# A change to a kernel

A Trainium2 kernel in raw Bass. Each change is traced through the code before it is run; then its result is given, and at the end why.

## The inputs

The reference program's inputs, by name, type and shape:

~~~text
x: float32 [64, 64, 1024]
cond_128: float32 [64, 128]
fside_S_0: float32 [64]
L0_cond_W0: float32 [128, 128]
L0_cond_b0: float32 [128]
L0_cond_W1: float32 [128, 128]
L0_cond_b1: float32 [128]
L0_cond_W2: float32 [128, 8]
L0_cond_b2: float32 [8]
L0_cond_weight: float32 [8, 64, 64, 1]
L0_cond_bias_k: float32 [8, 64]
L0_ffn_weight: float32 [1024, 1024]
L0_ffn_bias: float32 [1024]
L1_cond_weight: float32 [64, 16, 9]
L1_cond_c_weight: float32 [64, 128]
L1_ffn_W_q: int32 [1024, 1024]
L1_ffn_scale: float16 [1024, 8]
L1_ffn_zero: float16 [1024, 8]
L1_ffn_bias: float16 [1024]
~~~

## The kernel

This version passes the check below. Parts that the changes do not touch are left out, as marked.

~~~python
import concourse.bass as bass
from concourse import mybir
from contextlib import ExitStack
def adaln_ffn_kernel(nc, x, cond, fside, cw0, cb0, cw1, cb1, cw2, cb2, cwk, cbk,
                     f0w, f0b, convw, ctxw, f1q, f1s, f1z, f1b, out):
    fp32, bf16, fp16 = mybir.dt.float32, mybir.dt.bfloat16, mybir.dt.float16
    i32, i16 = mybir.dt.int32, mybir.dt.int16
    ALU, ACT, AX = mybir.AluOpType, mybir.ActivationFunctionType, mybir.AxisListType
    B, C, L = x.shape
    P = 128
    T = B * C // P
    NB = P // C
    K = cwk.shape[0]
    D = cond.shape[1]
    CG, TAPS = convw.shape[1], convw.shape[2]
    G = C // CG
    R8 = P // CG
    S = L // R8
    PAD = TAPS // 2
    KT = L // P
    NG = f1s.shape[1]
    H = 512
    Q4 = H // 2
    BG = NB * G
    SW = S + 2
    FP8_MAX, FP8_STEP = 448.0, 2.0 ** 20
    FP8_LEAST = 1.5 * 2.0 ** -6 * FP8_STEP
    assert (T, KT, R8, S, BG, D, L) == (32, 8, 8, 128, 8, P, 2 * H)
    x_t = x.rearrange("(t b) c l -> t (b c) l", b=NB)
    out_t = out.rearrange("(t b) c l -> t (b c) l", b=NB)
    ctx = ExitStack()
    with ctx:
        def sb(name, shape, dt):
            return ctx.enter_context(nc.sbuf_tensor(name, shape, dt))
        def sem(name):
            return ctx.enter_context(nc.semaphore(name))
        split_d = nc.dram_tensor("split_rows", (2, P, R8 * SW * 2), fp16, kind="Internal").ap()
        Y = sb("Y", [P, T * L], fp32)
        f0T = sb("f0T", [P, KT, L], bf16)
        f1T = sb("f1T", [P, KT, L], fp16)
        work = sb("work", [P, 9232], fp32)
        fixed = sb("fixed", [P, L], fp32)
        small = sb("small", [P, L], fp16)
        taps16 = sb("taps16", [P, 2, 2, G, R8, CG], fp16)
        consts = sb("consts", [P, 176], fp32)
        ident = sb("ident", [P, P], fp32)
        stat = sb("stat", [P, 48], fp32)
        def slot(n, k=1):
            return Y[:, n * L:(n + k) * L]
        def slot_dyn(t):
            return Y[:, bass.ds(t * L, L)]
        def mix_src(h, par, b):
            rows = pair[h][par * C:(par + 1) * C, :]
            return rows.rearrange("p (m c t b) -> p b t c m", m=2, c=KC // 2, t=T)[:, b]
        def mix_dst(h, par, b):
            rows = mixw[b * C:(b + 1) * C, :, b * C:(b + 1) * C]
            return rows.rearrange("p t (h c m o) -> p h o t c m", h=2, c=KC // 2, m=2)[:, h, par]
        def held(eng, value):
            return value if isinstance(value, int) else eng.snap(value)
        def w0c(r):
            return fixed[:, (r % 2) * H:(r % 2 + 1) * H].bitcast(bf16)
        def w1i(n):
            return (slot(16 + n) if n < 5 else work[:, (n * L):(n + 1) * L]).bitcast(i32)
        def last_raw(h):
            return work[:, (5 + h) * L + H:(6 + h) * L]
        def w1c(n):
            at = (8 * L, 7 * L, W0_SLOT, W0_SLOT, W0_SLOT + 1, 8 * L, 5 * L, 6 * L)[n]
            words = slot(at)[:, n % 2 * H:(n % 2 + 1) * H] if 2 <= n < 5 else work[:, at:at + H]
            return words.bitcast(fp16)
        mixw = work[:, 0:T * P].rearrange("p (t m) -> p t m", t=T)
        KC = P // K
        KF = C * C // KC
        KR = K * KC
        wkf = work[0:KR, 5 * L:5 * L + KF]
        attM = work[0:KR, 6 * L:6 * L + KC * B].rearrange("p (c b) -> p c b", c=KC)
        idle_rows = f1T[:, 0, 0:H]
        wide_taps = f0T[:, 0, 0:CG * R8 * 4].bitcast(fp32).rearrange("p (c j) -> p c j", c=CG)
        tapsf = slot(21)
        taps_rows = slot(22).rearrange("p (w c r) -> p w c r", w=R8, c=CG)
        mlp = slot(23)
        W0_SLOT = 24
        w0f = slot(W0_SLOT, 8).rearrange("p (r l) -> p r l", r=R8)
        wz = [work[:, 4096 + n * H:4096 + (n + 1) * H].bitcast(bf16) for n in range(2)]
        mw0, mw1 = mlp[:, 0:128], mlp[:, 128:256]
        emb, ctw = mlp[0:B, 256:384], mlp[:, 384:512]
        embT, ctwT = mlp[:, 512:576], mlp[:, 576:704]
        h0T, h1T = mlp[:, 704:768], mlp[:, 768:832]
        mw2 = mlp[:, 832:840]
        attR = mlp[0:B, 840:840 + KR]
        own_c = mlp[0:KR, 996:996 + KC]
        rowb = mlp[0:1, 976:984]
        mb0, mb1 = (f0T[0:1, R8 - 2, n * 2 * P:(n + 1) * 2 * P].bitcast(fp32) for n in range(2))
        ex = mlp[0:B, 986:994]
        fcol = mlp[:, 994:995]
        convraw = work[:, 9088:9088 + CG * TAPS].rearrange("p (c k) -> p c k", c=CG)
        mbk2 = f0T[0:KR, R8 - 1, 0:2 * P].bitcast(fp32)
        zs = small[:, 7 * P:8 * P]
        zero_of = lambda n: zs[:, n:KT * NG:KT]
        scale_of = lambda n: zs[:, KT * NG + n:2 * KT * NG:KT]
        zst = f0T[0:KT, 4:6, :].bitcast(fp16)
        expo = [work[:, n * H:(n + 1) * H].bitcast(bf16) for n in range(2)]
        qn = [work[:, L + n * H:L + (n + 1) * H].bitcast(bf16) for n in range(2)]
        qT = [work[:, 2 * L + n * H:2 * L + (n + 1) * H].bitcast(bf16).rearrange("p (k m) -> p k m", k=KT)
              for n in range(2)]
        wsum = work[:, 3 * L:4 * L]
        o = 4 * L
        split = work[:, o:o + R8 * SW].bitcast(fp16).rearrange("p (r s e) -> p r s e", r=R8, e=2)
        o += R8 * SW
        skewed = work[:, o - R8 * SW:o + 2].bitcast(fp16).rearrange("p (u q) -> p u q", u=2)[:, :, 0:R8 * SW]\
            .rearrange("p u (r s e) -> p u r s e", r=R8 // 2, e=2)
        convin = work[:, o:o + BG * SW].bitcast(fp16).rearrange("p (g s e) -> p g s e", g=BG, e=2)
        o += BG * SW
        y1s = [work[:, o + n * L:o + (n + 1) * L].bitcast(fp16).rearrange("p (e k m) -> p e k m", e=2, k=KT)
               for n in range(2)]
        NS = 3 * TAPS
        NC = NS + 2
        shifted = work[0:NC, o:o + L]
        b1_row = work[0:1, o + L:o + L + H].bitcast(fp16)
        b1_wide = fixed[0:1, :]
        assert o + 2 * L <= 8704
        ctxcol = consts[:, 0:T]
        window = consts[:, 32:32 + 2 * R8]
        windowp = consts[:, 48:72].bitcast(fp16).rearrange("p (u e) -> p e u", e=3)
        windowc = consts[:, 48:72].bitcast(fp16)
        tapcols = consts[:, 84:84 + 2 * NC]
        tapsum, tapsum2 = tapcols[:, 0:NS:3], tapcols[:, 1:NS:3]
        combT = work[0:NC, 8704:8704 + 2 * P]
        aggcol = consts[:, 144:144 + T]
        beside = [[(0, 1), (1, 1)], [(2, 1)]]
        cycle_groups = [[(3, 2), (5, 2)], [(7, 2), (9, 2)], [(11, 2), (13, 2)], [(15, 2), (17, 2)], [(19, 2), (21, 2)],
                        [(23, 2), (25, 1)], [(26, 2), (28, 1)], [(29, 2), (31, 0), (31, 1)]]
        groups = [g for c in beside + cycle_groups for g in c]
        NGRP = len(groups)
        amax_t = stat[:, 0:NGRP]
        part_max, w_part = stat[:, 40:41], stat[:, 33:34]
        w_rows = stat[:, 20:20 + R8]
        x_inv, w_inv = stat[:, 36:37], stat[:, 37:38]
        x_mul, w_mul = stat[:, 38:39], stat[:, 39:40]
        acc_neg = stat[:, 42:43]
        x_wide = consts[:, 80:81]
        nmax, rsum, rinv = stat[0:B, 43:44], stat[0:B, 44:45], stat[0:B, 45:46]
        gelu_probe = stat[:, 41:42]
        w_all, x_all = stat[0:1, 46:47], stat[0:1, 47:48]
        ones = work[0:1, 8960:8960 + P]
        ident_b = small[:, 0:P].bitcast(bf16)
        ident_h = small[:, P:2 * P]
        pair = [ctx.enter_context(nc.psum_tensor(f"pair{n}", [P, 2 * H], fp32)) for n in range(4)]
        ps = [pair[n // 2][:, (n % 2) * H:(n % 2 + 1) * H] for n in range(8)]
        def turned_taps(q):
            return tapsf[:, q * H:(q + 1) * H].rearrange("p (r f a) -> p f r a", r=R8 // 2, a=CG)
        def taps_part(e, q):
            return taps16[:, e, :, :, 4 * q:4 * q + 4].rearrange("p h g r a -> p (h g) r a")
        ld = {n: sem("ld_" + n) for n in ("emb", "mw0", "mw1", "mw2", "ctw", "mbk", "wk", "fcol", "zs", "b0", "b1",
                                          "convw", "window")}
        ld_w0 = [sem(f"ld_w0_{n}") for n in range(R8)]
        ld_f1 = [sem(f"ld_f1_{n}") for n in range(KT)]
        ld_x = [sem(f"ld_x{n}") for n in range(T)]
        ones_made = sem("ones_made")
        ident_zero = sem("ident_zero")
        mixw_zero = sem("mixw_zero")
        taps_zero = sem("taps_zero")
        window_zero = sem("window_zero")
        windowp_ones = sem("windowp_ones")
        agg_done = sem("agg_done")
        qT_in = [sem(f"qT_in{n}") for n in range(2)]
        ident_made = sem("ident_made")
        ident_cast = sem("ident_cast")
        mlp_mm = sem("mlp_mm")
        mlp_ev = sem("mlp_ev")
        own_made = sem("own_made")
        idle_zero = sem("idle_zero")
        mbk_zero = sem("mbk_zero")
        taps_made = sem("taps_made")
        taps_mm = sem("taps_mm")
        taps_ev = sem("taps_ev")
        taps_split = sem("taps_split")
        mix_mm = sem("mix_mm")
        placed_act = sem("placed_act")
        placed_dve = sem("placed_dve")
        zs_mm = sem("zs_mm")
        zs_ev = sem("zs_ev")
        w1_less = sem("w1_less")
        first_v = sem("first_v")
        first_wide = sem("first_wide")
        first_bits = sem("first_bits")
        first_sum = sem("first_sum")
        first_q = sem("first_q")
        q_turned = sem("q_turned")
        w_red = sem("w_red")
        w_chain = sem("w_chain")
        w_pe = sem("w_pe")
        w_step = sem("w_step")
        w0v = sem("w0v")
        w0v_first = sem("w0v_first")
        w0q = sem("w0q")
        w1d = sem("w1d")
        wT_mm = sem("wT_mm")
        wT_ev = sem("wT_ev")
        mixed = sem("mixed")
        mixed_ev = sem("mixed_ev")
        mixed_red = sem("mixed_red")
        x_pe = sem("x_pe")
        x_step = sem("x_step")
        ctx_done = sem("ctx_done")
        tapsum_red = sem("tapsum_red")
        tapcols_made = sem("tapcols_made")
        tapsum_made = sem("tapsum_made")
        tapsum_mm = sem("tapsum_mm")
        window_parts = sem("window_parts")
        wsum_mm = sem("wsum_mm")
        fixed_ev = sem("fixed_ev")
        shifted_mm = sem("shifted_mm")
        shifted_ev = sem("shifted_ev")
        fixed_mm = sem("fixed_mm")
        b1_cast = sem("b1_cast")
        ld_x2 = [sem(f"ld_x2_{n}") for n in range(2)]
        pads = sem("pads")
        wide_done = sem("wide_done")
        v_done = sem("v_done")
        q_step = sem("q_step")
        q_done = sem("q_done")
        f0_done = sem("f0_done")
        x1_done = sem("x1_done")
        hi_done = sem("hi_done")
        lo_done = sem("lo_done")
        moved_sp = [sem(f"moved_sp{b}") for b in range(NB)]
        moved_pool = [sem(f"moved_pool{b}") for b in range(NB)]
        split_out = sem("split_out")
        split_in = sem("split_in")
        conv_done = sem("conv_done")
        yhi_done = sem("yhi_done")
        ylo_done = sem("ylo_done")
        seeded = sem("seeded")
        f1_done = sem("f1_done")
        res_done = sem("res_done")
        stored = sem("stored")
        turns0 = {3 * r + 9 if r < R8 - 1 else T - 1: r for r in range(R8)}
        turns1 = {3 * n + 10: n for n in range(KT - 2)}
        turn_order = []
        for t in range(T):
            if t in turns0:
                turn_order.append(("w0", turns0[t]))
            if t in turns1:
                turn_order.append(("w1", turns1[t]))
        turn_order += [("w1", KT - 2), ("w1", KT - 1)]
        def turn_at(kind, n):
            return turn_order.index((kind, n))
        def split_row(g):
            return split[g * CG:(g + 1) * CG].rearrange("p r s e -> p (r s e)")
        def conv_row(g):
            return convin[:, g].rearrange("p s e -> p (s e)")
        block = ctx.enter_context(nc.Block())
        @block.sync
        def _(sp):
            row = lambda a: a.rearrange("(a n) -> a n", a=1)
            f0_rows = f0w.rearrange("(r s) l -> s r l", r=R8)
            def load_mixing(t):
                sp.dma_start(slot(t), x_t[t]).then_inc(ld_x[t], 16)
            def load_w0(r):
                sp.dma_start(w0f[:, r, :], f0_rows[:, r, :]).then_inc(ld_w0[r], 16)
            def load_w1(n):
                sp.dma_start(w1i(n), f1q[n * P:(n + 1) * P, :]).then_inc(ld_f1[n], 16)
            sp.dma_start(emb, cond).then_inc(ld["emb"], 16)
            sp.dma_start(mw0, cw0).then_inc(ld["mw0"], 16)
            sp.dma_start(mb0, row(cb0)).then_inc(ld["mw0"], 16)
            for r in range(3):
                load_w0(r)
            load_w0(3)
            load_mixing(0)
            sp.wait_ge(mbk_zero, 1)
            for b in range(NB):
                sp.dma_start(mbk2[0:KR:KC, b * C:(b + 1) * C], cbk).then_inc(ld["mbk"], 16)
            load_w0(4)
            load_w0(5)
            load_mixing(1)
            load_w0(6)
            load_w0(7)
            for z, src in enumerate((f1z, f1s)):
                sp.dma_start(zst[:, z, :], src.rearrange("(n p) g -> n (p g)", p=P)).then_inc(ld["zs"], 16)
            for n in range(7):
                for t in range(2 * n + 1, 2 * n + 3):
                    if t > 1:
                        load_mixing(t)
                if n == 5:
                    sp.wait_ge(mix_mm, 2)
                    sp.wait_ge(mlp_mm, 6)
                load_w1(n)
                if n in (1, 2):
                    r = slice((n - 1) * C, n * C)
                    sp.dma_start(ctw[r, :], ctxw).then_inc(ld["ctw"], 16)
                    sp.dma_start(fcol[r, :], fside.rearrange("(p a) -> p a", a=1)).then_inc(ld["fcol"], 16)
            load_mixing(15)
            sp.wait_ge(taps_split, 4)
            load_mixing(21)
            load_mixing(22)
            for t in range(16, 21):
                sp.wait_ge(w1_less, t - 15)
                load_mixing(t)
            sp.wait_ge(wT_mm, turn_at("w1", 1) + 1)
            load_w1(7)
            sp.wait_ge(ctx_done, 2)
            sp.wait_ge(agg_done, 2)
            load_mixing(23)
            for r in range(R8 - 1):
                sp.wait_ge(w0q, r + 1)
                if r < 2:
                    sp.wait_ge(wT_mm, turn_at("w1", 3 + r) + 1)
                load_mixing(W0_SLOT + r)
            for h in range(2):
                sp.wait_ge(w1_less, 6 + h)
                sp.dma_start(last_raw(h), x_t[T - 1, :, h * H:(h + 1) * H]).then_inc(ld_x[T - 1], 16)
            def load_x(t, n):
                sp.dma_start(slot_dyn(t), x_t[t]).then_inc(ld_x2[n], 16)
            def store(t):
                sp.wait_ge(res_done, 2 * t + 2)
                sp.wait_ge(x_step, 4)
                sp.dma_start(out_t[t], slot_dyn(t)).then_inc(stored, 16)
            def turn_q(t, n):
                sp.wait_ge(q_done, t - 2)
                sp.wait_ge(x_step, 4)
                load_x(t, n)
                sp.dma_start_transpose(out=qT[n], in_=qn[n]).then_inc(qT_in[n], 16)
            def turn(t, n, conv_read):
                both, back = held(sp, 2 * t + 2), held(sp, 16 * t - 16)
                if conv_read is not None:
                    conv_read = held(sp, conv_read)
                sp.wait_ge(lo_done, both)
                sp.dma_start(split_d[n], split.rearrange("p r s e -> p (r s e)")).then_inc(split_out, 16)
                sp.wait_ge(split_out, back)
                if conv_read is not None:
                    sp.wait_ge(conv_done, conv_read)
                sp.dma_start(convin.rearrange("p g s e -> p g (s e)"),
                             split_d[n].rearrange("(g c) (r f) -> (c r) g f", g=BG, r=R8)).then_inc(split_in, 16)
# ... lines 334 to 336 left out
            def move(t):
                sp.wait_ge(lo_done, 2 * t + 2)
                for b in range(NB):
                    if t:
                        sp.wait_ge(conv_done, b + 1)
                    for g in (b * G, b * G + 1):
                        sp.dma_start(conv_row(g), split_row(g)).then_inc(moved_sp[b], 16)
# ... lines 344 to 352 left out
            def phase2(t, n, more):
                store(t - 3)
                turn(t, n, 2 * t)
                if more:
                    turn_q(t + 2, n)
# ... lines 358 to 403 left out
            def times_w1(n):
                pool.wait_ge(zs_ev, 1)
                pool.wait_ge(w1_less, n + 1)
                nc.gpsimd.tensor_tensor(grp(w1c(n)), grp(w1c(n)), wide(scale_of(n)), ALU.mult).then_inc(w1d, 1)
            def round_w0(r):
                if r >= 2:
                    pool.wait_ge(wT_mm, turn_at("w0", r - 2) + 1)
                pool.wait_ge(w_chain, 3 * r + 3)
                nc.gpsimd.tensor_tensor(w0c(r), w0f[:, r, :], wz[r % 2], ALU.subtract).then_inc(w0q, 1)
# ... lines 413 to 484 left out
            def keep_mixed(t):
                for h in range(2 if t == T - 1 else 1):
                    c = slice(h * H, (h + 1) * H) if t == T - 1 else slice(0, L)
                    act.wait_ge(mixed, t + 1 + h)
                    if t == T - 1:
                        act.wait_ge(w0q, R8)
                    nc.scalar.activation(slot(t)[:, c], pair[t % 2][:, c], ACT.Identity, bias=aggcol[:, t:t + 1])\
                        .then_inc(mixed_ev, 1)
            def keep_turned(dst, dt, at):
                act.wait_ge(wT_mm, at + 1)
                pb = ps[4 + at % 2][:, :].bitcast(dt).rearrange("p (k q) -> p k q", k=KT)
                nc.scalar.copy(dst, pb).then_inc(wT_ev, 1)
            def keep_w0(r):
                keep_turned(f0T[:, :, r * P:(r + 1) * P], bf16, turn_at("w0", r))
            def keep_w1(n):
                keep_turned(f1T[:, :, n * P:(n + 1) * P], fp16, turn_at("w1", n))
            def scale_w0(r):
                if r >= 2:
                    act.wait_ge(w0q, r - 1)
                nc.scalar.activation(wz[r % 2], w0f[:, r, :], ACT.Copy, scale=w_mul).then_inc(w0v, 1)
            def scaled(t, n=None):
                if n is None:
                    act.wait_ge(first_q, 6)
                else:
                    act.wait_ge(q_done, t - 3)
                nc.scalar.activation(expo[1 if n is None else n], slot_dyn(t), ACT.Copy, scale=x_wide).then_inc(wide_done, 1)
                nc.scalar.activation(slot_dyn(t), slot_dyn(t), ACT.Copy, scale=x_mul).then_inc(v_done, 1)
            def first_scaled(t):
                for h in range(2):
                    c = slice(h * H, (h + 1) * H)
                    act.wait_ge(x_step, 2)
                    if t == 0:
                        act.wait_ge(first_wide, h + 1)
                    nc.scalar.activation(slot(t)[:, c], slot(t)[:, c], ACT.Copy, scale=x_mul).then_inc(first_v, 1)
            def keep_first_q(t, h):
                pb = ps[(6 if t == 2 else 4) + h][:, 0:H // 2].bitcast(bf16).rearrange("p (k m) -> p k m", k=KT // 2)
                act.wait_ge(q_turned, 2 * t + h + 1)
                if t == 2:
                    act.wait_ge(f0_done, 2)
                nc.scalar.copy(qT[t % 2][:, 4 * h:4 * h + 4, :], pb).then_inc(qT_in[t % 2], 8)
# ... lines 525 to 537 left out
            def first_hi(h):
                act.wait_ge(x1_done, h + 1)
                s = slice(h * S // 2, (h + 1) * S // 2)
                v = slot(0).rearrange("p (s u r) -> p u r s", u=2, r=R8 // 2)
                nc.scalar.copy(skewed[:, :, :, s, 0], v[:, :, :, s]).then_inc(hi_done, 1)
            def yhi(t, n):
                for b in range(NB):
                    act.wait_ge(conv_done, 2 * t + b + 1)
                    nc.scalar.copy(y1s[n][:, 0, :, b * C:(b + 1) * C].rearrange("p r (g a) -> p g r a", g=G),
                                   ps[4 + b][:, :].rearrange("p (g r a) -> p g r a", g=G, r=R8)).then_inc(yhi_done, 1)
            def keep_sums(h):
                act.wait_ge(shifted_mm, h + 1)
                nc.scalar.copy(shifted[0:NS, h * H:(h + 1) * H], ps[h][0:NS, :]).then_inc(shifted_ev, 1)
            def keep_fixed(h):
                c = slice(h * H, (h + 1) * H)
                act.wait_ge(fixed_mm, h + 1)
                nc.scalar.copy(fixed[:, c], ps[2 + h][:, :]).then_inc(fixed_ev, 1)
                act.wait_ge(wsum_mm, h + 1)
                nc.scalar.copy(wsum[:, c], ps[6 + h][:, :]).then_inc(fixed_ev, 1)
# ... lines 557 to 608 left out
            def loop_step(t, n):
                scaled(t + 2, n)
                hi(t)
                yhi(t - 1, 1 - n)
# ... lines 613 to 622 left out
        def round_offset(dve, src, z, mul, step, n0):
            nc.vector.tensor_scalar(z.bitcast(i16), z.bitcast(i16), 0x7F80, 0x0040,
                                    ALU.bitwise_and, ALU.bitwise_or).then_inc(step, 1)
            dve.wait_ge(step, n0 + 1)
            nc.vector.tensor_scalar(z, z, 1.5 * 2.0 ** -6, FP8_STEP, ALU.max, ALU.mult).then_inc(step, 1)
            dve.wait_ge(step, n0 + 2)
            nc.vector.scalar_tensor_tensor(out=src, in0=src, scalar=mul, in1=z, op0=ALU.mult, op1=ALU.add)\
                .then_inc(step, 1)
        @block.vector
        def _(dve):
            def clear_mixw(n):
                nc.vector.memset(mixw[:, n * R8:(n + 1) * R8, :], 0.0).then_inc(mixw_zero, 1)
# ... lines 635 to 642 left out
            def largest_w0(r):
                dve.wait_ge(ld_w0[r], 16)
                nc.vector.tensor_reduce(w_rows[:, r:r + 1], w0f[:, r, :], AX.X, ALU.max,
                                        apply_absolute_value=True).then_inc(w_red, 1)
# ... lines 647 to 660 left out
            def scales(inv, mul, src, step):
                nc.vector.tensor_scalar(inv, src, 1e-12, 1.0 / FP8_MAX, ALU.max, ALU.mult).then_inc(step, 1)
                dve.wait_ge(step, 1)
                nc.vector.reciprocal(mul, inv).then_inc(step, 1)
                dve.wait_ge(step, 2)
            def place_last():
                dve.wait_ge(mixw_zero, 4)
                dve.wait_ge(mix_mm, 2)
                for b in range(NB):
                    ev = nc.vector.tensor_copy(mix_dst(1, 1, b), mix_src(1, 1, b))
                ev.then_inc(placed_dve, 1)
            def largest_mixed(n):
                t, k = groups[n]
                if t < T - 1:
                    dve.wait_ge(mixed_ev, t + k)
                    part = slot(t, k)
                else:
                    dve.wait_ge(mixed_ev, T + k)
                    part = slot(t)[:, k * H:(k + 1) * H]
                nc.vector.tensor_reduce(stat[:, n:n + 1], part, AX.X, ALU.max,
                                        apply_absolute_value=True).then_inc(mixed_red, 1)
            def less_w1(n):
                dve.wait_ge(zs_ev, 1)
                dve.wait_ge(ld_f1[n], 16)
                if 2 <= n < 5:
                    dve.wait_ge(w0q, n // 4 + 1)
                if n == 5:
                    dve.wait_ge(wT_mm, turn_at("w1", 0) + 1)
                if n >= 6:
                    dve.wait_ge(w1_less, n)
                grp = lambda a: a.rearrange("p (g k) -> p g k", g=NG)
                zero = zero_of(n).unsqueeze(2).to_broadcast([P, NG, L // NG])
                nc.vector.tensor_tensor(grp(w1c(n)), grp(w1i(n)), zero, ALU.subtract).then_inc(w1_less, 1)
# ... lines 694 to 714 left out
            for r in range(R8):
# ... lines 716 to 718 left out
                less_w1(r)
                for g in cycle_groups[r]:
                    largest_mixed(groups.index(g))
            dve.wait_ge(mixed_red, NGRP)
# ... lines 723 to 757 left out
            def offset(t, n):
                dve.wait_ge(wide_done, t - 2)
                z = expo[n].bitcast(i16)
                nc.vector.tensor_scalar(z, z, 0x7F80, 0x0040, ALU.bitwise_and, ALU.bitwise_or).then_inc(q_step, 1)
                dve.wait_ge(q_step, 2 * t - 5)
                dve.wait_ge(v_done, t - 2)
                nc.vector.scalar_tensor_tensor(out=slot_dyn(t), in0=expo[n], scalar=FP8_LEAST, in1=slot_dyn(t),
                                               op0=ALU.max, op1=ALU.add).then_inc(q_step, 1)
            def quantise(t, n, ge):
                dve.wait_ge(qT_in[n], ge)
                dve.wait_ge(q_step, 2 * t - 4)
                nc.vector.scalar_tensor_tensor(out=qn[n], in0=expo[n], scalar=FP8_LEAST, in1=slot_dyn(t), op0=ALU.max,
                                               op1=ALU.subtract).then_inc(q_done, 1)
            def residual0(t, n, ge, hs=(0, 1)):
                dve.wait_ge(ld_x2[n], ge)
                for h in hs:
                    dve.wait_ge(f0_done, 2 * t + h + 1)
                    v = Y[:, bass.ds(t * L + h * H, H)]
                    nc.vector.scalar_tensor_tensor(out=v, in0=ps[h][:, :], scalar=acc_neg, in1=v, op0=ALU.mult,
                                                   op1=ALU.add).then_inc(x1_done, 1)
            def first_lo(h):
                dve.wait_ge(hi_done, h + 1)
                s = slice(h * S // 2, (h + 1) * S // 2)
                v = slot(0).rearrange("p (s u r) -> p u r s", u=2, r=R8 // 2)
                nc.vector.tensor_tensor(skewed[:, :, :, s, 1], v[:, :, :, s], skewed[:, :, :, s, 0], ALU.subtract)\
                    .then_inc(lo_done, 1)
            def lo(t):
                v = slot_dyn(t).rearrange("p (s r) -> p r s", r=R8)
                for h in range(2):
                    dve.wait_ge(hi_done, 2 * t + h + 1)
                    r = slice(4 * h, 4 * h + 4)
                    s = slice(h, h + S)
                    nc.vector.tensor_tensor(split[:, r, s, 1], v[:, r, :], split[:, r, s, 0], ALU.subtract)\
                        .then_inc(lo_done, 1)
            def ylo(t, n):
                for b in range(NB):
                    dve.wait_ge(yhi_done, 2 * t + b + 1)
                    part = lambda e: y1s[n][:, e, :, b * C:(b + 1) * C].rearrange("p r (g a) -> p g r a", g=G)
                    nc.vector.tensor_tensor(part(1), ps[4 + b][:, :].rearrange("p (g r a) -> p g r a", g=G, r=R8),
                                            part(0), ALU.subtract).then_inc(ylo_done, 1)
            def residual1(t, h):
                dve.wait_ge(f1_done, 2 * t + h + 1)
                v = Y[:, bass.ds(t * L + h * H, H)]
                nc.vector.tensor_tensor(v, ps[2 + h][:, :], v, ALU.add).then_inc(res_done, 1)
            def seed(t, h, first=False):
                if not first:
                    dve.wait_ge(res_done, 2 * t - 1 + h)
                c = slice(h * H, (h + 1) * H)
                nc.vector.scalar_tensor_tensor(out=ps[2 + h][:, :], in0=wsum[:, c], scalar=ctxcol[:, bass.ds(t, 1)],
                                               in1=fixed[:, c], op0=ALU.mult, op1=ALU.add).then_inc(seeded, 1)
# ... lines 808 to 835 left out
            def step(t, n, ge, more=True):
                residual1(t - 3, 1)
                if more:
                    offset(t + 1, 1 - n)
                    quantise(t + 1, 1 - n, ge if n else ge - 16)
                seed(t - 2, 1)
                residual0(t, n, ge)
                lo(t)
                residual1(t - 2, 0)
                ylo(t - 1, 1 - n)
                seed(t - 1, 0)
# ... lines 847 to 870 left out
        def _(pe):
            mm = nc.tensor.matmul
            def keep_clock(n, cols=P):
                for _ in range(n):
                    mm(ps[7][:, 0:cols], idle_rows[:, 0:P], idle_rows[:, 0:cols], start=True, stop=True)
# ... lines 876 to 879 left out
            nc.tensor.transpose(ps[0][:, 0:B], emb, ident[0:B, 0:B]).then_inc(mlp_mm, 1)
            pe.wait_ge(ld["mw0"], 32)
            pe.wait_ge(ones_made, 1)
            mm(ps[1][:, 0:B], mb0, ones[0:1, 0:B], start=True, stop=False)
            keep_clock(2)
            pe.wait_ge(mlp_ev, 1)
            mm(ps[1][:, 0:B], mw0, embT, start=False, stop=True).then_inc(mlp_mm, 1)
            pe.wait_ge(ld["mw1"], 32)
            mm(ps[2][:, 0:B], mb1, ones[0:1, 0:B], start=True, stop=False)
            pe.wait_ge(mlp_ev, 2)
            mm(ps[2][:, 0:B], mw1, h0T, start=False, stop=True).then_inc(mlp_mm, 1)
            pe.wait_ge(ld["mw2"], 32)
            mm(ps[3][0:B, 0:K], ones[0:1, 0:B], rowb, start=True, stop=False)
            pe.wait_ge(mlp_ev, 3)
            mm(ps[3][0:B, 0:K], h1T, mw2, start=False, stop=True).then_inc(mlp_mm, 1)
            keep_clock(16)
            pe.wait_ge(mlp_ev, 7)
            nc.tensor.transpose(ps[6][0:KR, 256:256 + B], attR, ident[0:B, 0:B]).then_inc(mlp_mm, 1)
            def turned_tap_rows(ws):
                pe.wait_ge(taps_made, 3)
                for w in ws:
                    last = nc.tensor.transpose(pair[2][:, w * P:(w + 1) * P],
                                               taps_rows[:, w].rearrange("p c r -> p (c r)"), ident[:, :])
                if w == R8 - 1:
                    last.then_inc(taps_mm, 1)
            keep_clock(8)
            pe.wait_ge(ld["wk"], 16)
            for h in range(2):
                pe.wait_ge(mlp_ev, 8 + h)
                for m in range(2):
                    last = mm(ps[2 * h + m][:, :], wkf[:, m * 2 * C:(m + 1) * 2 * C],
                              attM[:, h * KC // 2:(h + 1) * KC // 2].rearrange("p c b -> p (c b)"),
                              start=True, stop=True)
                last.then_inc(mix_mm, 1)
            turned_tap_rows(range(R8))
            pe.wait_ge(ld["mbk"], 32)
            mm(ps[6][:, 320:384], mbk2, attM[:, 0, :], start=True, stop=True).then_inc(mlp_mm, 1)
            def mixed_tile(t):
                pe.wait_ge(ld_x[t], 32 if t == T - 1 else 16)
                if t >= 2:
                    pe.wait_ge(mixed_ev, t - 1)
                for h in range(2):
                    raw = last_raw(h) if t == T - 1 else slot(t)[:, h * H:(h + 1) * H]
                    last = mm(ps[2 * (t % 2) + h][:, :], mixw[:, t, :], raw, start=True, stop=True)
                    if h or t == T - 1:
                        last.then_inc(mixed, 1)
                    if t == 4 and h == 0:
                        pe.wait_ge(w_red, R8 + 2)
                        mm(ps[7][:, 128:129], ones, w_all, start=True, stop=True).then_inc(w_pe, 1)
            def turned(at, dt, src, idt):
                if at >= 2:
                    pe.wait_ge(wT_ev, at - 1)
                else:
                    pe.wait_ge(taps_ev, 1)
                pb = ps[4 + at % 2][:, :].bitcast(dt)
                for k in range(KT):
                    last = nc.tensor.transpose(pb[:, k * P:(k + 1) * P], src(k), idt)
                last.then_inc(wT_mm, 1)
            def turned0(r):
                pe.wait_ge(ident_cast, 3)
                pe.wait_ge(w0q, r + 1)
                turned(turn_at("w0", r), bf16, lambda k: w0c(r)[:, k * P:(k + 1) * P], ident_b)
            def turned1(n):
                pe.wait_ge(w1d, n + 1)
                turned(turn_at("w1", n), fp16, lambda k: w1c(n)[:, bass.ds(R8 - 1 - k, S, R8)], ident_h)
            pe.wait_ge(placed_act, 2)
            pe.wait_ge(placed_dve, 1)
            for t in range(T):
                mixed_tile(t)
                if t == 3:
                    pe.wait_ge(w_red, R8 + 1)
                    nc.tensor.transpose(ps[7][0:1, 0:P], w_part, ident[:, :]).then_inc(w_pe, 1)
                if t == 4:
                    pe.wait_ge(ident_cast, 3)
                    pe.wait_ge(agg_done, 2)
                    pe.wait_ge(ld["zs"], 32)
                    for z in range(2):
                        for g in range(NG):
                            o8 = (z * NG + g) * KT
                            last = nc.tensor.transpose(ps[6][:, 384:384 + P // 2].bitcast(fp16)[:, o8:o8 + KT],
                                                       zst[:, z, g::NG], ident_h[0:KT, 0:KT])
                    last.then_inc(zs_mm, 1)
                if t == 11:
                    pe.wait_ge(ld["ctw"], 32)
                    nc.tensor.transpose(ps[6][:, P:2 * P], ctw, ident[:, :]).then_inc(mlp_mm, 1)
                if t == 13:
                    pe.wait_ge(mlp_ev, 10)
                    mm(ps[6][:, 0:B], ctwT, embT, start=True, stop=True).then_inc(mlp_mm, 1)
                if t == 17:
                    pe.wait_ge(w_step, 2)
                    pe.wait_ge(tapsum_red, 2)
                    for k in range(2):
                        last = nc.tensor.transpose(ps[7][0:NC, H - (2 - k) * P:H - (1 - k) * P],
                                                   tapcols[:, k * NC:(k + 1) * NC], ident[:, :])
                    last.then_inc(tapsum_mm, 1)
                if t in turns0:
                    turned0(turns0[t])
                if t in turns1:
                    turned1(turns1[t])
            def turned_first_q(t, h):
                pb = ps[(6 if t == 2 else 4) + h][:, 0:H // 2].bitcast(bf16)
                pe.wait_ge(first_q, 2 * t + h + 1)
                if t == 1:
                    pe.wait_ge(qT_in[0], 8 * h + 8)
                if t == 2:
                    pe.wait_ge(fixed_ev, 2 * h + 2)
                for k in range(4):
                    at = (4 * h + k) * P
                    last = nc.tensor.transpose(pb[:, k * P:(k + 1) * P], qn[t % 2][:, at:at + P], ident_b)
                last.then_inc(q_turned, 1)
            def keep_clock_wide(n):
                for _ in range(n):
                    mm(ps[5][:, :], ident_b, f0T[:, 0, 0:H], start=True, stop=True)
            def first_ffn0_by_columns():
                for h in range(2):
                    pe.wait_ge(shifted_ev, h + 1)
                    for k in range(KT):
                        if h == 0 and k % 4 == 0:
                            pe.wait_ge(qT_in[0], 2 * k + 8)
                        last = mm(ps[h][:, :], qT[0][:, k, :], f0T[:, k, h * H:(h + 1) * H],
                                  start=(k == 0), stop=(k == KT - 1))
                    last.then_inc(f0_done, 1)
            def first_ffn0(t, n, before):
                for kh in range(2):
                    pe.wait_ge(qT_in[n], before + 8 * kh + 8)
                    for h in range(2):
                        if kh == 0:
                            if t:
                                pe.wait_ge(x1_done, 2 * t - 1 + h)
                            else:
                                pe.wait_ge(shifted_ev, h + 1)
                        for k in range(4 * kh, 4 * kh + 4):
                            last = mm(ps[h][:, :], qT[n][:, k, :], f0T[:, k, h * H:(h + 1) * H],
                                      start=(k == 0), stop=(k == KT - 1))
                        if kh:
                            last.then_inc(f0_done, 1)
            def ffn0(t, n, ge):
                pe.wait_ge(qT_in[n], ge)
                for h in range(2):
                    pe.wait_ge(x1_done, 2 * t - 1 + h)
                    for k in range(KT):
                        last = mm(ps[h][:, :], qT[n][:, k, :], f0T[:, k, h * H:(h + 1) * H],
                                  start=(k == 0), stop=(k == KT - 1))
                    last.then_inc(f0_done, 1)
            def conv(t, first=False):
                if not (isinstance(t, int) and t < 2):
                    pe.wait_ge(split_in, 16 * t - 16)
                for b in range(NB):
                    if isinstance(t, int) and t < 2:
                        pe.wait_ge(moved_sp[b], 32 * t + 32)
                        pe.wait_ge(moved_pool[b], 32 * t + 32)
                    if not first:
                        pe.wait_ge(ylo_done, 2 * t - 1 + b)
                    for g in range(G):
                        parts = [(xp, wp, h) for xp, wp in ((0, 0), (0, 1), (1, 0)) for h in range(2)]
                        for j, (xp, wp, h) in enumerate(parts):
                            last = mm(ps[4 + b][:, g * P:(g + 1) * P], convin[:, b * G + g, h:h + S, xp],
                                      taps16[:, wp, h, g].rearrange("p r a -> p (r a)"),
                                      start=(j == 0), stop=(j == len(parts) - 1))
                    last.then_inc(conv_done, 1)
            def ffn1(t, n, h):
                pe.wait_ge(ylo_done, 2 * t + 2)
                pe.wait_ge(seeded, 2 * t + 1 + h)
                for e in range(2):
                    for k in range(KT):
                        last = mm(ps[2 + h][:, :], y1s[n][:, e, k, :], f1T[:, k, h * H:(h + 1) * H],
                                  start=False, stop=(e == 1 and k == KT - 1), skip_group_check=True)
                last.then_inc(f1_done, 1)
            def weight_sums(h, ks):
                c = slice(h * H, (h + 1) * H)
                for k in ks:
                    last = mm(ps[h][0:NS, :], windowc[:, 3 * (R8 - 1 - k):3 * (R8 - 1 - k) + NS], f1T[:, k, c],
                              start=(k == 0), stop=(k == KT - 1))
                if ks[-1] == KT - 1:
                    last.then_inc(shifted_mm, 1)
            def fixed_part(h):
                pe.wait_ge(shifted_ev, h + 1)
                mm(ps[2 + h][:, :], combT[:, 0:P], shifted[:, h * H:(h + 1) * H], start=True, stop=True)\
                    .then_inc(fixed_mm, 1)
            def wsum_part(h):
                mm(ps[6 + h][:, :], combT[:, P:2 * P], shifted[:, h * H:(h + 1) * H], start=True, stop=True)\
                    .then_inc(wsum_mm, 1)
            for n in (KT - 2, KT - 1):
                turned1(n)
            pe.wait_ge(wT_ev, 2 * KT - 2)
            pe.wait_ge(window_parts, 2)
            pe.wait_ge(windowp_ones, 1)
            pe.wait_ge(mixed_ev, T - 1)
            weight_sums(0, range(0, 5))
            pe.wait_ge(mixed_red, NGRP + 1)
            nc.tensor.transpose(ps[7][0:1, 0:P], part_max, ident[:, :]).then_inc(x_pe, 1)
            weight_sums(0, range(5, KT))
            pe.wait_ge(mixed_red, NGRP + 2)
            mm(ps[7][:, 128:129], ones, x_all, start=True, stop=True).then_inc(x_pe, 1)
            pe.wait_ge(wT_ev, 2 * KT)
            weight_sums(1, range(KT))
            pe.wait_ge(tapsum_made, 1)
            pe.wait_ge(ld["b0"], 32)
            pe.wait_ge(mixed_ev, T + 1)
            fixed_part(0)
            turned_first_q(0, 0)
            wsum_part(0)
            turned_first_q(0, 1)
            first_ffn0_by_columns()
            turned_first_q(1, 0)
            turned_first_q(1, 1)
            fixed_part(1)
            first_ffn0(1, 1, 0)
            pe.wait_ge(x_step, 4)
            wsum_part(1)
            turned_first_q(2, 0)
            keep_clock_wide(4)
            turned_first_q(2, 1)
            keep_clock_wide(6)
            pe.wait_ge(taps_split, 4)
            conv(0, True)
            first_ffn0(2, 0, 16)
            def step(t, n, ge, first=False):
                if not first:
                    ffn0(t, n, ge)
                ffn1(t - 2, n, 0)
                conv(t - 1)
                ffn1(t - 2, n, 1)
            step(2, 0, 32, True)
            step(3, 1, 32)
            with pe.Fori(4, T - 1, 2) as i:
                step(i, 0, 8 * i + 16)
                step(i + 1, 1, 8 * i + 16)
            ffn1(T - 2, 0, 0)
            conv(T - 1)
            ffn1(T - 2, 0, 1)
            ffn1(T - 1, 1, 0)
            for n in range(2):
                pe.wait_ge(seeded, 2 * T + n)
                for e in range(2):
                    for k in range(KT):
                        last = mm(ps[3 * (1 - n)][:, 0:Q4], y1s[1][:, e, k, :],
                                  f1T[:, k, H + n * Q4:H + (n + 1) * Q4],
                                  start=False, stop=(e == 1 and k == KT - 1), skip_group_check=True)
                last.then_inc(f1_done, 1)
_INS = ['x', 'cond_128', 'fside_S_0', 'L0_cond_W0', 'L0_cond_b0', 'L0_cond_W1', 'L0_cond_b1', 'L0_cond_W2',
        'L0_cond_b2', 'L0_cond_weight', 'L0_cond_bias_k', 'L0_ffn_weight', 'L0_ffn_bias', 'L1_cond_weight',
        'L1_cond_c_weight', 'L1_ffn_W_q', 'L1_ffn_scale', 'L1_ffn_zero', 'L1_ffn_bias']
def kernel(**inputs):
    import numpy as _np
    import concourse.bacc as _bacc
    from concourse import mybir as _mybir
    from concourse.bass_utils import run_bass_kernel_spmd as _run
    nc = _bacc.Bacc("TRN2", target_bir_lowering=False, num_devices=1)
    arrays, args = {}, []
    for name in _INS:
        a = _np.ascontiguousarray(inputs[name])
        arrays[f"in_{name}_dram"] = a
        args.append(nc.dram_tensor(f"in_{name}_dram", a.shape, _mybir.dt.from_np(a.dtype), kind="ExternalInput").ap())
    out = nc.dram_tensor("out_dram", inputs['x'].shape, _mybir.dt.float32, kind="ExternalOutput").ap()
    adaln_ffn_kernel(nc, *args, out)
    return _run(nc, [arrays], core_ids=[0]).results[0]["out_dram"]
~~~

## The check

Each version is built for the chip and then run in the instruction-level simulator with its race detector on. The run must end, and the outputs must be finite and agree with the reference within bounds. A version can fail by a data race, a semaphore race, a deadlock, NaN or inf, wrong values, a read of memory that it has not written, or a refusal by the build. The simulator fills memory that was never written with NaN and refuses most reads of bytes that still belong to an earlier tile.

## Change 1, to the kernel above

~~~diff
--- before.py
+++ after.py
@@ -127,8 +127,8 @@
         combT = work[0:NC, 8704:8704 + 2 * P]
         aggcol = consts[:, 144:144 + T]
         beside = [[(0, 1), (1, 1)], [(2, 1)]]
-        cycle_groups = [[(3, 2), (5, 2)], [(7, 2), (9, 2)], [(11, 2), (13, 2)], [(15, 2), (17, 2)], [(19, 2), (21, 2)],
-                        [(23, 2), (25, 1)], [(26, 2), (28, 1)], [(29, 2), (31, 0), (31, 1)]]
+        cycle_groups = [[(3, 2), (5, 2)], [(7, 2), (9, 1)], [(10, 2), (12, 1)], [(13, 2), (15, 2)], [(17, 2), (19, 1)],
+                        [(20, 2), (22, 2)], [(24, 2), (26, 2)], [(28, 2), (30, 1), (31, 0), (31, 1)]]
         groups = [g for c in beside + cycle_groups for g in c]
         NGRP = len(groups)
         amax_t = stat[:, 0:NGRP]
@@ -1077,6 +1077,7 @@
             pe.wait_ge(ld["b0"], 32)
             pe.wait_ge(mixed_ev, T + 1)
             fixed_part(0)
+            keep_clock_wide(2)
             turned_first_q(0, 0)
             wsum_part(0)
             turned_first_q(0, 1)
~~~

### Trace

1. Hunk 1 rewrites `cycle_groups`, the tile groups whose absolute maximum goes to column n of `stat`. It touches `groups`, `NGRP`, `amax_t`, the `mixed_ev` wait values and the `mixed_red` total. Hunk 2 adds `keep_clock_wide(2)` on the PE between `fixed_part(0)` and `turned_first_q(0, 0)`. It touches bank `ps[5]`, `ident_b` and `f0T[:, 0, 0:H]`.

2. Coverage. The old lists hold 3 + 7·2 + 3 = 20 groups; the new ones 3 + 7·2 + 4 = 21. The new tiles run 0, 1, 2; 3-6; 7-8, 9; 10-11, 12; 13-16; 17-18, 19; 20-23; 24-27; 28-29, 30, and both halves of 31. Nothing is missed or doubled. The tuples are all distinct, so `groups.index(g)` yields 0 to 20, and there are still eight lists for `for r in range(R8)`.

3. Does the larger NGRP collide in `stat`? `amax_t = stat[:, 0:NGRP]` is now columns 0 to 20, and `w_rows = stat[:, 20:20 + R8]` is columns 20 to 27. Column 20 is therefore shared: `largest_w0(0)` writes it early and group (31, 1), index 20, writes it last. Under the old count the two regions only touched.

4. Whether that overlap does harm depends on the last use of `w_rows`. The reduction into `w_part` is left out, but the printed PE waits place it: `pe.wait_ge(w_red, R8 + 1)` precedes the transpose of `w_part` at t == 3, and `w_red` R8 + 2 precedes the matmul with `w_all`. `scale_w0` scales by `w_mul`, and `round_w0` waits `w_chain` at 3r + 3 before it increments `w0q`. Group (31, 1) waits `mixed_ev` at T + 1 = 33, which ACT reaches only after `act.wait_ge(w0q, R8)`. The eighth `w0q` needs all the rounding done with the scale derived from `w_rows`. The late write to column 20 is thus ordered behind both the `w_rows` write and its read by a semaphore chain. No printed line reads `w_rows` after that.

5. Value: `amax_t` column 20 must hold the new maximum when it is reduced. `tensor_reduce` overwrites it, and `dve.wait_ge(mixed_red, NGRP)` waits for all 21 increments. The PE waits `NGRP + 1` and `NGRP + 2` move with the name. The stale weight maximum cannot survive into the x scale.

6. Could the regrouping block DVE? The highest tile per cycle was 6, 10, 14, 18, 22, 25, 28, 31 and is now 6, 9, 12, 16, 19, 23, 27, 31. Every cycle needs the same or less progress before DVE goes on to the next `less_w1`, so no new circular wait arises. First trip: (3, 2) waits 5, which is tiles 0 to 4. Middle: (17, 2) waits 19 and (19, 1) waits 20. Last: (28, 2) waits 30, (30, 1) waits 31, (31, 0) waits 32, (31, 1) waits 33. Tiles 0 to 30 give 31 increments and tile 31 gives two, so 33 is reached and every value matches its data.

7. Are the deferred tiles rewritten before reduction? Tiles 9 to 30 stay in their slots until `first_scaled` and later scaling, which need `x_step`; that follows the x maximum, hence `mixed_red`. Reading a tile later is harmless.

8. Hunk 2: who still uses `ps[5]`? Turns with odd `at` write it and ACT's `keep_turned` reads it. PE has already executed `pe.wait_ge(wT_ev, 2 * KT)`, 16, the total of eight w0 and eight w1 turns, so every such read has finished. At that time the sums use `ps[0]`, `ps[1]`, the fixed parts `ps[2]` and `ps[6]`, and the scale `ps[7]`. No printed access of another engine hits bank 5.

9. Next writer of the bank: `turned_first_q(0, 1)` puts bf16 transposes in `ps[4 + 1]`, on the same PE. The Trainium skill states that matmuls complete in program order, and that a 2-byte transpose overwrites rather than accumulates. ACT reads only after `q_turned` 2, so the filler is finished and gone.

10. Operands: `f0T[:, 0, 0:H]` comes from `keep_w0(0..3)`, complete under `wT_ev` 16. `ident_b` is ready since `ident_cast` 3 was awaited. Both are bf16, the output is 512 fp32, exactly one bank, and the helper is defined above the call. No semaphore count moves. The early `wide_taps` alias on those bytes is used in lines left out, but the filler only reads them, after the last `keep_w0`.

11. Weighing: the riskiest access is the write of `stat` column 20 over `w_rows`. It is closed by `act.wait_ge(w0q, R8)` ahead of `mixed_ev` 33. The filler on bank 5 is closed by `pe.wait_ge(wT_ev, 2 * KT)`. A left-out late use of `w_rows` is the remaining doubt; the forecast is a pass.

Verdict before the run: it passes the check (chance of passing: 88 in 100).

### Result

The version passed the check.

## Why change 1 passed

A near version failed with a data race:

~~~text
PsumBankConflict: PSUM bank conflict (core 0): Activation READ(pair2) and the earlier PE WRITE(pair2) both use PSUM bank 5, partitions 0-31, and nothing orders them: the earlier instruction is PE instruction #297 and engine Activation is only synchronized with PE instructions through #296.
Prior Instruction I-1833 :  PE Matmult out=[dt.float32@pair2_set+512:[[1024, 128], [1, 512]]] in=[dt.bfloat16@f0T_set:[[8192, 128], [1, 512]], dt.bfloat16@small_set:[[1024, 128], [1, 128]]] start_tensor_calc=True stop_tensor_calc=True tile_size=(128, 128) tile_position=(0, 0) 
[cut]
~~~

From that version to this one:

~~~diff
--- before.py
+++ after.py
@@ -1082,5 +1082,4 @@
             wsum_part(0)
             turned_first_q(0, 1)
-            keep_clock_wide(1)
             first_ffn0_by_columns()
             turned_first_q(1, 0)
~~~

The place most easily broken is bank 5. `keep_clock_wide` writes `ps[5]`, which is the second half of `pair2`, and `keep_first_q(0, 1)` on ACT later reads the same bank. The filler is safe where this version puts it. `pe.wait_ge(wT_ev, 2 * KT)` has already retired ACT's reads of the turned weights. ACT's next read waits `act.wait_ge(q_turned, 2 * t + h + 1)`, here 2, an increment that PE issues after the two filler matmuls. The Trainium skill says matmuls complete in program order.

The near version also had `keep_clock_wide(1)` after `turned_first_q(0, 1)`. That matmul follows the increment, so ACT's wait covers PE only through #296, and #297 writes bank 5 unordered with the read. The message names `pair2_set+512`, `f0T_set` and `small_set`, which are that filler's output and operands. The reader is likely `keep_first_q(0, 1)`; the message names only an Activation read. The next printed writer after that read, `turned_first_q(1, 1)`, waits `qT_in[0]` at 16.

The rule comes from the message, and the Trainium skill's PSUM page agrees: two engines on one bank and quadrant must be ordered.

The other hunk holds too: all 32 tiles are covered by 21 groups, and column 20 of `stat` is rewritten only behind `act.wait_ge(w0q, R8)`.

The trace in hindsight. The forecast was right. Steps 8 and 9 decided it, bounding the filler between `wT_ev` 16 and `q_turned` 2; the near version shows what happens when the filler falls after the second bound. Recounted: 20 groups became 21, the highest tiles per cycle are 6, 9, 12, 16, 19, 23, 27, 31, and the last `mixed_ev` wait is 33. Steps 3 and 4 rested partly on left-out lines for the reduction of `w_rows` into `w_part`; step 10 did so for `wide_taps`. The pass settles, for the simulator, the doubt about a late reader of `stat` column 20. It settles nothing about the chip.

To carry over. When a filler matmul is added between transposes that another engine evacuates, check whether it is issued before or after the increment that releases the reader of its bank. After that increment it needs a wait that covers the reader's completion.
